# A change to a kernel

A Trainium2 kernel in raw Bass. Each change is traced through the code before it is run; then its result is given, and at the end why.

## The inputs

The reference program's inputs, by name, type and shape:

~~~text
r_dense: float32 [2048, 13]
r_sparse: int32 [2048, 26]
L0_rec_tables: float32 [26, 1250, 32]
L0_rec_lin_sparse_w: float32 [26, 1250]
L0_rec_lin_dense_w: float32 [13]
L0_rec_conv1_w: float32 [128, 676]
L0_rec_conv1_b: float32 [128]
L0_rec_conv2_w: float32 [128, 1664]
L0_rec_conv2_b: float32 [128]
L0_rec_cin_w: float32 [128, 1]
L0_rec_cin_b: float32 [1]
L0_rec_W1: float32 [845, 1024]
L0_rec_b1: float32 [1024]
L0_rec_W2: float32 [1024, 512]
L0_rec_b2: float32 [512]
L0_rec_W3: float32 [512, 256]
L0_rec_b3: float32 [256]
L0_rec_deep_w: float32 [256, 1]
L0_rec_deep_b: float32 [1]
L0_rec_bias: float32 [1]
~~~

## The kernel

This version passes the check below. Parts that the changes do not touch are left out, as marked.

~~~python
from contextlib import ExitStack
import numpy as np
import concourse.bass as bass
from concourse import mybir
F32 = mybir.dt.float32
F32R = mybir.dt.float32r
I32 = mybir.dt.int32
ALU = mybir.AluOpType
ACT = mybir.ActivationFunctionType
AX_X = mybir.AxisListType.X
P = 128
B, M, V, D, ND = 2048, 26, 1250, 32, 13
ROW = D + 1
TILES = B // P
STEP_D = 8
STEPS = D // STEP_D
Q = STEP_D // 2
COLS = STEP_D * P
CHUNK = 512
H = 64
PAIRS = M // 2
K1 = 3
NU = PAIRS + K1
F1N, F2N, F3N = 1024, 512, 256
KD = 7
DEEP_ROWS = M * ROW + ND
LAST_E = M * ROW - (KD - 1) * P
LAST_K = LAST_E + ND
GROUPS = B // CHUNK
QUARTER = P // 4
PAIR_ROWS = ((1, slice(QUARTER, 3 * QUARTER)), (0, slice(0, QUARTER)), (0, slice(3 * QUARTER, P)))
def second_of_pair(p):
    return int(QUARTER <= p < 3 * QUARTER)
ACCS = [(0, m) for m in range(F1N // P)] + [(1, m) for m in range(F2N // P)] + [(2, m) for m in range(F3N // P)]
LAYER_ROWS = (KD, F1N // P, F2N // P)
HIDDEN = (F1N + F2N) // P
assert len(ACCS) % 2 == 0
PER_GROUP = 14
PART = 16
ORDER = [3, 10, 4, 0, 7, 11, 5, 1, 8, 2, 9, 12, 6]
BY_PE = (3, 4, 7, 8, 9, 10)
assert sorted(ORDER) == list(range(PAIRS))
BY_DMA = tuple(n for n in range(PAIRS) if n not in BY_PE)
STEP_WORK = (
    ("fill", (("K", 0), ("K", 1), ("K", 2))),
    ("of_last", (9, 10, 11, 12)),
    ("fill", (("T", 0), ("D", 0), ("D", 1))),
    ("first", 0),
    ("fill", (3, 4)),
    ("of_this", (0, 1, 2)),
    ("first", 1),
    ("fill", (7, 8)),
    ("of_this", (3, 4)),
    ("fill", (9, 10)),
    ("of_this", (5, 6, 7, 8)),
)
LEFT = STEP_WORK[1][1]
SL_DEEP = 2
DEEP_PARTS = range(0, 4), range(4, KD)
SLOTS = 3
PRO_FILLS = 6
DUMPS = 2
def step_fills(sl, ahead):
    fills = [use for kind, what in STEP_WORK if kind == "fill" for use in what]
    if ahead == 0 and sl == STEPS - 1:
        fills = [use for use in fills if not is_k(use)]
    if ahead == 0 and sl >= STEPS - 2:
        fills = [use for use in fills if not is_t(use)]
    if ahead == 0 or sl != SL_DEEP:
        fills = [use for use in fills if not is_d(use)]
    return fills
def is_k(use):
    return isinstance(use, tuple) and use[0] == "K"
def is_t(use):
    return isinstance(use, tuple) and use[0] == "T"
def is_d(use):
    return isinstance(use, tuple) and use[0] == "D"
def is_product(use):
    return isinstance(use, int)
def group_of(n):
    return int(2 * ORDER[n] >= PER_GROUP)
assert all(group_of(BY_PE[i]) != group_of(BY_PE[i + 1]) for i in range(0, len(BY_PE), 2))
def fill_at(sl, use, ahead):
    return sum(len(step_fills(i, ahead)) for i in range(sl)) + step_fills(sl, ahead).index(use)
# ... lines 85 to 87 left out
    return (past + here)[len(past) + place - SLOTS]
TILE_FILLS = sum(len(step_fills(sl, 1)) for sl in range(STEPS))
assert TILE_FILLS % SLOTS == 0 and PRO_FILLS % SLOTS == 0
AHEAD = 6, 14, 20
assert AHEAD[-1] <= M
def feature_pairs():
    rows = [(k, p) for k in range(K1) for p in range(P)]
    pairs = {(0, h): (h, h) for h in range(M)}
    free = [r for r in rows if r not in pairs]
    for h in range(M):
        for m in range(h + 1, M):
            pairs[free.pop(0)] = (h, m)
    return pairs
def build(nc, table, sparse, dense_t, lin_dense, pair_a, pair_b, diag_a, diag_b, w2rows, conv1_b, conv2_b,
          cin_w, scalars, W1, b1, W2, b2, W3, b3, deep_w, select, ident_f, out):
    with ExitStack() as ctx:
        def sb(name, shape, dt=F32):
            return ctx.enter_context(nc.sbuf_tensor(name, shape, dt))
        def pb(name, shape, dt=F32):
            return ctx.enter_context(nc.psum_tensor(name, shape, dt))
        def sem(name):
            return ctx.enter_context(nc.semaphore(name))
        deep_t = sb("deep_t", [P, KD, B])
        sum1 = sb("sum1", [P, B])
        sum2 = sb("sum2", [P, B])
        lin_sum = sb("lin_sum", [P, TILES])
        idf = sb("idf", [P, P])
# ... lines 115 to 127 left out
        IDX_N = TILES * M
# ... lines 129 to 139 left out
        def sc(name, shape, dt=F32):
            return cin.enter_context(nc.sbuf_tensor(name, shape, dt))
        idx_all = sc("idx_all", [P, TILES, M], I32)
        idx_stage = sc("idx_stage", [P, M], I32)
        emb = sc("emb", [P, 2 * PER_GROUP, ROW])
        halves = sc("halves", [P, D, 2, 2, PART], F32R)
        idr = sc("idr", [P, P], F32R)
        sel = sc("sel", [P, NU, P], F32R)
        w1s = sc("w1s", [P, K1, P])
        w2s = sc("w2s", [P, PAIRS, H])
# ... lines 150 to 152 left out
        x0t = [sc(f"x0t{i}", [P, CHUNK], F32R) for i in range(STEPS)]
        xk = [sc(f"xk{i}", [P, COLS]) for i in range(2)]
        r1 = sc("r1", [P, STEPS, CHUNK])
# ... lines 156 to 166 left out
        bc = [pb(f"bc{i}", [P, COLS]) for i in range(SLOTS)]
        xn = pb("xn", [P, CHUNK])
        y2 = pb("y2", [P, CHUNK])
        x0_rows = nc.dram_tensor("x0_rows", (TILES, M * ROW, P), F32, kind="Internal").ap()
        idx_loaded = sem("idx_loaded")
        sel_loaded = sem("sel_loaded")
        w1_loaded = sem("w1_loaded")
        w2_loaded = sem("w2_loaded")
        deep_loaded = sem("deep_loaded")
# ... lines 176 to 179 left out
        w1_step = sem("w1_step")
        pads_cleared = sem("pads_cleared")
        sel_rounded = sem("sel_rounded")
        bias_summed = sem("bias_summed")
        idx_staged = sem("idx_staged")
        pool_held = sem("pool_held")
        sp_held = sem("sp_held")
        gathered = sem("gathered")
        high_made = sem("high_made")
        low_made = sem("low_made")
        lin_done = sem("lin_done")
        x0t_copied = sem("x0t_copied")
        deep_copied = sem("deep_copied")
        dumped = sem("dumped")
        spread = [sem(f"spread{i}") for i in range(len(BY_DMA))]
        filled = sem("filled")
# ... lines 196 to 200 left out
        xn_read = sem("xn_read")
        y2_read = sem("y2_read")
        r1_step = sem("r1_step")
# ... lines 204 to 215 left out
        ALL_STEPS = TILES * STEPS
        def filled_by(t, sl, use, ahead):
            return t * TILE_FILLS + (PRO_FILLS + fill_at(sl, use, ahead) + 1)
        def slot_of(sl, use, ahead):
            return fill_at(sl, use, ahead) % SLOTS
        def squared_by(s, k):
            return s * K1 + (K1 + k + 1)
        def multiplied_by(s, n):
            return s * PAIRS + (n + 1)
        def contracted_by(s, n):
            return s * PAIRS + (n + 1)
        def k_contracted_by(s, c):
            return s * 2 + (2 + c + 1)
        def product(n):
            return hp[BY_PE.index(n)] if n in BY_PE else xb[BY_DMA.index(n)]
        GATHERED = 16 * M
        FOLDS = 2
        SUMS = STEPS - 1 + FOLDS
        def part_view(i, c):
            return halves[:, c:D:2, :, i, 0:PER_GROUP].rearrange("p (s q) g m -> p s q g m", q=Q)
        def numbers(c):
            return emb[:, :, 0:D].rearrange("p (g m) (s c q) -> p c s q g m", m=PER_GROUP, c=2, q=Q)[:, c, :, :, :, :]
        def over_tiles(eng, tile):
            tile(0, True, 2)
            with eng.Fori(1, TILES - 2) as t:
                tile(t, False, 2)
            tile(TILES - 2, False, 1)
            tile(TILES - 1, False, 0)
        N_ACC = len(ACCS)
        def over_groups(eng, group):
            group(0, True, False)
            with eng.Fori(1, GROUPS - 1) as g:
                group(g, False, False)
            group(GROUPS - 1, False, True)
        X_AFTER = {F1N // P + i: range(2 * i, min(2 * i + 2, KD)) for i in range(-(-KD // 2))}
        def x_tile(k):
            return slice(0, LAST_K if k == KD - 1 else P)
        def weights_by(g, a):
            return g * (16 * N_ACC // 2) + 16 * (a // 2 + 1)
        block = ctx.enter_context(nc.Block())
        SEL_LOADED, W1_LOADED, W2_LOADED, DEEP_LOADED, END_LOADED = 48, 80, 48, 64, 112
        @block.sync
        def _(sp):
            sp.dma_start(raw_idx, sparse.rearrange("(t p) m -> p t m", p=P)).then_inc(idx_loaded, 16)
            sp.dma_start(idf[:, :], ident_f).then_inc(sel_loaded, 16)
            for i in range(2):
                half = slice(i * NU // 2, (i + 1) * NU // 2)
                sp.dma_start(hp[i][:, :].rearrange("p (u o) -> p u o", o=P), select[:, half, :]).then_inc(sel_loaded, 16)
            for dst, src in ((bias1[:, :], conv1_b.rearrange("(p o) -> p o", o=1)), (w1a, pair_a), (w1b, pair_b),
                             (da, diag_a), (db, diag_b)):
# ... lines 266 to 279 left out
            def load_weights(a):
                layer, m = ACCS[a]
                sp.dma_start(w_raw[a % 2][:, 0:LAYER_ROWS[layer], :], (W1, W2, W3)[layer][m]).then_inc(w_loaded[a % 2], 16)
            load_weights(0)
            def hold():
                sp.sem_inc(sp_held, 1)
            def dump(t):
                sp.wait_ge(deep_copied, t * 2 + 2)
                hold()
                cols = bass.ds(t * P, P)
                sp.dma_start(x0_rows[bass.ds(t, 1), 0:(KD - 1) * P, :].rearrange("t (k p) b -> p (t k) b", p=P),
                             deep_t[:, 0:KD - 1, cols]).then_inc(dumped, 16)
                sp.dma_start(x0_rows[bass.ds(t, 1), (KD - 1) * P:M * ROW, :].rearrange("t p b -> p (t b)"),
                             deep_t[0:LAST_E, KD - 1, cols]).then_inc(dumped, 16)
            def await_dump(t):
                sp.wait_ge(dumped, t * (16 * DUMPS) + 16 * DUMPS)
                hold()
            def spread_by_dma(t, sl, i):
                for f, parts in PAIR_ROWS:
                    first = (2 * ORDER[BY_DMA[i]] + f) * ROW + sl * STEP_D
                    row = x0_rows[bass.ds(t, 1), first:first + STEP_D, :].rearrange("t d b -> t (d b)")
                    sp.dma_start(xb[i][parts, :], row.to_broadcast([parts.stop - parts.start, COLS])).then_inc(spread[i], 16)
            def tile(t, is_first, ahead):
                for sl in range(STEPS):
                    s = t * STEPS + sl
                    if sl == SL_DEEP + 1 and ahead > 0:
                        dump(t + 1)
                    for i, n in enumerate(BY_DMA):
                        if not (is_first and sl == 0):
                            sp.wait_ge(contracted, contracted_by(s - 1, n))
                            hold()
                        spread_by_dma(t, sl, i)
                if ahead > 0:
                    await_dump(t + 1)
            dump(0)
            await_dump(0)
            over_tiles(sp, tile)
            sp.wait_ge(contracted, ALL_STEPS * PAIRS)
            load_weights(1)
            def deep_group(g, is_first, is_last):
                for a in range(N_ACC):
                    if not (is_last and a + 2 >= N_ACC):
# ... lines 322 to 326 left out
            sp.dma_start(out.rearrange("(g n) -> g n", n=CHUNK),
                         orow[0:32 * (GROUPS - 1) + 1:32, :]).then_inc(stored, 16)
            sp.wait_ge(stored, 16)
        @block.gpsimd
        def _(pool):
            nc.gpsimd.iota(field_base, [[0, TILES], [V, M]], base=0, channel_multiplier=0).then_inc(iota_done, 1)
            nc.gpsimd.memset(halves[:, :, :, :, :].bitcast(F32), 0.0).then_inc(pads_cleared, 1)
            nc.gpsimd.memset(emb[:, M:2 * PER_GROUP, :], 0.0).then_inc(pads_cleared, 1)
            def hold():
                pool.sem_inc(pool_held, 1)
            def stage(t):
                hold()
                nc.gpsimd.tensor_copy(idx_stage[:, :], idx_all[:, bass.ds(t, 1), :].rearrange("p a m -> p (a m)")).then_inc(idx_staged, 1)
                pool.wait_ge(idx_staged, t + 1)
                hold()
            def gather(fields):
                for m in fields:
                    nc.gpsimd.indirect_dma_start(
                        out=emb[:, m, :], out_offset=None, in_=table,
                        in_offset=bass.IndirectOffsetOnAxis(ap=idx_stage[:, m:m + 1], axis=0)).then_inc(gathered, 16)
            def make_low(t):
                pool.wait_ge(high_made, t * 2 + 2)
                for c in range(2):
                    nc.gpsimd.tensor_tensor(part_view(1, c), numbers(c), part_view(0, c), ALU.subtract).then_inc(low_made, 1)
            def add_up(t, sl, r, step, read, each, out_sum):
                s = t * STEPS + sl
                pool.wait_ge(read, s * each + each)
                if sl > 1:
                    pool.wait_ge(step, t * SUMS + (sl - 1))
                nc.gpsimd.tensor_tensor(r[:, 0, :], r[:, 0, :], r[:, sl, :], ALU.add).then_inc(step, 1)
                if sl == STEPS - 1:
                    pool.wait_ge(step, t * SUMS + (STEPS - 1))
                    nc.gpsimd.tensor_tensor(r[:, 0, 0:2 * P], r[:, 0, 0:2 * P], r[:, 0, 2 * P:4 * P], ALU.add).then_inc(step, 1)
                    pool.wait_ge(step, t * SUMS + STEPS)
                    nc.gpsimd.tensor_tensor(out_sum[:, bass.ds(t * P, P)], r[:, 0, 0:P], r[:, 0, P:2 * P], ALU.add).then_inc(step, 1)
            pool.wait_ge(idx_step, 4)
            stage(0)
            gather(range(M))
            make_low(0)
            def free_emb(t, dense_turned):
                pool.wait_ge(filled, dense_turned)
                pool.wait_ge(lin_done, t + 1)
                pool.wait_ge(low_made, t * 2 + 2)
                stage(t + 1)
            free_emb(0, 3)
            gather(range(AHEAD[2]))
            def tile(t, is_first, ahead):
                if not is_first:
                    add_up(t - 1, STEPS - 1, r2, r2_step, y2_read, 1, sum2)
                if ahead > 0:
                    gather(range(AHEAD[2], M))
                add_up(t, 1, r1, r1_step, xn_read, 2, sum1)
                if ahead > 0:
                    make_low(t + 1)
                add_up(t, 2, r1, r1_step, xn_read, 2, sum1)
                add_up(t, 1, r2, r2_step, y2_read, 1, sum2)
                if ahead > 1:
                    free_emb(t + 1, filled_by(t, SL_DEEP, ("D", 1), ahead))
                    gather(range(AHEAD[0]))
                add_up(t, 3, r1, r1_step, xn_read, 2, sum1)
                if ahead > 1:
                    gather(range(AHEAD[0], AHEAD[1]))
                add_up(t, 2, r2, r2_step, y2_read, 1, sum2)
                if ahead > 1:
                    gather(range(AHEAD[1], AHEAD[2]))
            over_tiles(pool, tile)
            add_up(TILES - 1, STEPS - 1, r2, r2_step, y2_read, 1, sum2)
        @block.vector
        def _(dve):
# ... lines 396 to 419 left out
            def sum_linear(t):
                dve.wait_ge(gathered, t * GATHERED + GATHERED)
                nc.vector.tensor_reduce(lin_sum[:, bass.ds(t, 1)], emb[:, 0:M, D], AX_X, ALU.add).then_inc(lin_done, 1)
            sum_linear(0)
            def tile(t, is_first, ahead):
                for sl in range(STEPS):
                    s = t * STEPS + sl
                    start = is_first and sl == 0
                    for n in range(PAIRS):
                        if n == 0:
                            dve.wait_ge(xk_made, s * 2 + 2)
                        if n in BY_PE:
                            dve.wait_ge(filled, filled_by(t, sl, n, ahead))
                            if not start:
                                dve.wait_ge(contracted, contracted_by(s - 1, n))
                            x = bc[slot_of(sl, n, ahead)]
                        else:
                            i = BY_DMA.index(n)
                            dve.wait_ge(spread[i], s * (16 * len(PAIR_ROWS)) + 16 * len(PAIR_ROWS))
                            x = xb[i]
                        nc.vector.tensor_tensor(product(n)[:, :], x[:, :], xk[sl % 2][:, :], ALU.mult).then_inc(multiplied, 1)
                        if n == 8 and sl == 1 and ahead > 0:
                            sum_linear(t + 1)
            over_tiles(dve, tile)
            def lower_x(g, k):
                dve.wait_ge(x_high, g * KD + (k + 1))
                rows = x_tile(k)
                nc.vector.tensor_tensor(x_lo[rows, k, :], deep_t[rows, k, bass.ds(g * CHUNK, CHUNK)], x_hi[rows, k, :],
                                        ALU.subtract).then_inc(x_low, 1)
# ... lines 449 to 468 left out
            over_groups(dve, deep_group)
        @block.tensor
        def _(pe):
            def turn_x0(slot, sl):
                for q in range(Q):
                    d = sl * STEP_D + 2 * q
                    last = nc.tensor.matmul(bc[slot][:, q * P:(q + 1) * P],
                                            halves[:, d:d + 2, :, :, :].rearrange("p c g i m -> p (c g i m)"),
                                            idr[:, :], start=True, stop=True)
                last.then_inc(filled, 1)
            def turn_deep(slot, ks):
                rows = emb[:, 0:M, :].rearrange("p m e -> p (m e)")
                for at, k in enumerate(ks):
                    n = min(P, M * ROW - k * P)
                    last = nc.tensor.transpose(bc[slot][0:n, at * P:(at + 1) * P], rows[:, k * P:k * P + n], idf[:, :])
                last.then_inc(filled, 1)
            def spread_pair(n, slot, x):
                for c in range(2):
                    first = H * c + (H // 2) * group_of(n)
                    rows = slice(first, first + H // 2)
                    last = nc.tensor.matmul(bc[slot][:, c * CHUNK:(c + 1) * CHUNK], sel[rows, ORDER[n], :], x[rows, :],
                                            start=True, stop=True)
                last.then_inc(filled, 1)
            def spread_sum(k, slot, x):
                for c in range(2):
                    rows = slice(H * c, H * c + H)
                    last = nc.tensor.matmul(bc[slot][:, c * CHUNK:(c + 1) * CHUNK], sel[rows, PAIRS + k, :], x[rows, :],
                                            start=True, stop=True)
                last.then_inc(filled, 1)
# ... lines 498 to 508 left out
            def slot_free(t, sl, use, is_first, ahead):
# ... lines 510 to 515 left out
                if is_product(held):
                    pe.wait_ge(multiplied, multiplied_by(s, held))
                elif is_k(held):
                    pe.wait_ge(squared, squared_by(s, held[1]))
                elif is_t(held):
                    pe.wait_ge(x0t_copied, s + 3)
                else:
                    pe.wait_ge(deep_copied, t * 2 + (3 + held[1]))
            def fill(t, sl, use, ahead):
                slot = slot_of(sl, use, ahead)
                s = t * STEPS + sl
                if is_product(use):
                    spread_pair(use, slot, x0t[sl])
                elif is_k(use):
                    if use[1] == 0:
                        pe.wait_ge(x0t_copied, s + 2)
                    spread_sum(use[1], slot, x0t[(sl + 1) % STEPS])
                elif is_t(use):
                    if sl == 2:
                        pe.wait_ge(low_made, t * 2 + 4)
                    turn_x0(slot, (sl + 2) % STEPS)
                else:
                    turn_deep(slot, DEEP_PARTS[use[1]])
            pe.wait_ge(sel_rounded, 3)
            pe.wait_ge(low_made, 2)
            turn_x0(0, 0)
            turn_x0(1, 1)
            turn_deep(2, range(KD))
            for k in range(K1):
                pe.wait_ge(x0t_copied, min(k + 1, 2))
                if k == 2:
                    pe.wait_ge(deep_copied, 2)
                spread_sum(k, k, x0t[0])
            pe.wait_ge(w1_step, 7)
            pe.wait_ge(squared, K1)
            contract_k(0)
# ... lines 552 to 555 left out
            def tile(t, is_first, ahead):
                for sl in range(STEPS):
                    s = t * STEPS + sl
                    start = is_first and sl == 0
                    final = ahead == 0 and sl == STEPS - 1
                    there = step_fills(sl, ahead)
                    for kind, what in STEP_WORK:
                        if kind == "fill":
                            uses = [use for use in what if use in there]
                            for use in uses:
                                if is_product(use):
                                    slot_free(t, sl, use, is_first, ahead)
                            for use in uses:
                                if not is_product(use):
                                    slot_free(t, sl, use, is_first, ahead)
                                fill(t, sl, use, ahead)
                        elif kind == "of_last" and not start:
                            for n in what:
                                pe.wait_ge(multiplied, multiplied_by(s - 1, n))
                                contract(n)
                        elif kind == "of_this":
                            if what[0] == 0 and not start:
                                pe.wait_ge(y2_read, s)
                            for n in what:
                                pe.wait_ge(multiplied, multiplied_by(s, n))
                                contract(n)
                        elif kind == "first" and not final:
                            if what == 0:
                                pe.wait_ge(squared, squared_by(s, K1 - 1))
                            pe.wait_ge(xn_read, s * 2 + (2 + what))
                            contract_k(what)
                    if final:
                        for n in LEFT:
                            pe.wait_ge(multiplied, multiplied_by(s, n))
                            contract(n)
# ... lines 591 to 628 left out
            for c in range(CHUNK // P):
                for g in range(GROUPS):
                    t = g * (CHUNK // P) + c
                    last = nc.tensor.matmul(xn[32 * g:32 * g + 1, c * P:(c + 1) * P], lin_sum[:, t:t + 1], idf[:, :],
                                            start=False, stop=True, skip_group_check=True)
            last.then_inc(out_ready, 1)
        @block.scalar
        def _(act):
            act.wait_ge(sel_loaded, SEL_LOADED)
            nc.scalar.activation(idr[:, :], idf[:, :], ACT.Copy).then_inc(sel_rounded, 1)
            for i in range(2):
                half = slice(i * NU // 2, (i + 1) * NU // 2)
                nc.scalar.activation(sel[:, half, :], hp[i][:, :].rearrange("p (u o) -> p u o", o=P), ACT.Copy).then_inc(sel_rounded, 1)
            act.wait_ge(w1_loaded, W1_LOADED)
            nc.scalar.activation(xk[0][:, 0:1], bias1[:, :], ACT.Sigmoid)
            def make_high(t):
                act.wait_ge(gathered, t * GATHERED + GATHERED)
                for c in range(2):
                    nc.scalar.activation(part_view(0, c), numbers(c), ACT.Copy).then_inc(high_made, 1)
            def copy_x0(slot, sl):
                nc.scalar.activation(x0t[sl][:, :], bc[slot][:, 0:CHUNK], ACT.Copy).then_inc(x0t_copied, 1)
            def copy_deep(slot, t, ks, at):
                cols = bass.ds(t * P, P)
                src = bc[slot][:, at * P:(at + len(ks)) * P].rearrange("p (k b) -> p k b", b=P)
                return nc.scalar.activation(deep_t[:, ks[0]:ks[-1] + 1, cols], src, ACT.Copy)
            def copy_deep_last(slot, t, at):
                cols = bass.ds(t * P, P)
                nc.scalar.activation(deep_t[0:LAST_E, KD - 1, cols], bc[slot][0:LAST_E, at * P:(at + 1) * P],
                                     ACT.Copy).then_inc(deep_copied, 1)
            def square(k, slot):
                nc.scalar.activation(sq[k][:, :], bc[slot][:, :], ACT.Square).then_inc(squared, 1)
            def read_xn(slot, sl, c):
                cols = slice(c * CHUNK, (c + 1) * CHUNK)
                nc.scalar.activation(xk[slot][0:H, cols], xn[0:H, :], ACT.Sigmoid, bias=bias1[0:H, :])
                nc.scalar.activation(xk[slot][H:P, cols], xn[0:H, :], ACT.Sigmoid, bias=bias1[0:H, :]).then_inc(xk_made, 1)
                nc.scalar.activation(r1[H * c:H * c + H, sl, :], xn[H:P, :], ACT.Sigmoid, bias=bias1[H:P, :]).then_inc(xn_read, 1)
            def read_y2(s, sl):
                act.wait_ge(contracted, s * PAIRS + PAIRS)
                nc.scalar.activation(r2[:, sl, :], y2[:, :], ACT.Sigmoid, bias=bias2[:, :]).then_inc(y2_read, 1)
            act.wait_ge(pads_cleared, 2)
            make_high(0)
            for i in range(2):
                act.wait_ge(filled, i + 1)
                copy_x0(i, i)
            act.wait_ge(filled, 3)
            act.wait_ge(w1_step, 7)
            copy_deep(2, 0, range(KD - 1), 0).then_inc(deep_copied, 1)
            copy_deep_last(2, 0, KD - 1)
            for k in range(K1):
                act.wait_ge(filled, 3 + k + 1)
                square(k, k)
            for c in range(2):
# ... lines 681 to 683 left out
            def tile(t, is_first, ahead):
                for sl in range(STEPS):
                    s = t * STEPS + sl
                    start = is_first and sl == 0
                    there = step_fills(sl, ahead)
                    for kind, what in STEP_WORK:
                        if kind == "fill":
                            for use in what:
                                if is_k(use) and use in there:
                                    act.wait_ge(filled, filled_by(t, sl, use, ahead))
                                    act.wait_ge(k_contracted, k_contracted_by(s - 1, 1))
                                    square(use[1], slot_of(sl, use, ahead))
                                if is_t(use) and use in there:
                                    act.wait_ge(filled, filled_by(t, sl, use, ahead))
                                    copy_x0(slot_of(sl, use, ahead), (sl + 2) % STEPS)
                                if is_d(use) and use in there:
                                    act.wait_ge(filled, filled_by(t, sl, use, ahead))
                                    if use[1] == 0:
                                        copy_deep(slot_of(sl, use, ahead), t + 1, DEEP_PARTS[0], 0).then_inc(deep_copied, 1)
                                    else:
                                        copy_deep(slot_of(sl, use, ahead), t + 1, DEEP_PARTS[1][:-1], 0)
                                        copy_deep_last(slot_of(sl, use, ahead), t + 1, KD - 1 - DEEP_PARTS[1][0])
                        elif kind == "of_last" and not start:
                            if sl == 1 and not is_first:
                                act.wait_ge(r2_step, t * SUMS)
                            read_y2(s - 1, (sl - 1) % STEPS)
                        elif kind == "first" and ("K", 0) in there:
                            act.wait_ge(k_contracted, k_contracted_by(s, what))
                            if what == 0:
                                act.wait_ge(multiplied, s * PAIRS + 1)
                                if sl == STEPS - 1:
                                    act.wait_ge(r1_step, (t + 1) * SUMS)
                            read_xn((sl + 1) % 2, (sl + 1) % STEPS, what)
                            if what == 1 and sl == 1 and ahead > 0:
                                make_high(t + 1)
            over_tiles(act, tile)
            def upper_x(g, k):
                rows = x_tile(k)
                nc.scalar.activation(x_hi[rows, k, :], deep_t[rows, k, bass.ds(g * CHUNK, CHUNK)],
                                     ACT.Copy).then_inc(x_high, 1)
# ... lines 724 to 761 left out
def kernel(r_dense, r_sparse, L0_rec_tables, L0_rec_lin_sparse_w, L0_rec_lin_dense_w, L0_rec_conv1_w,
# ... lines 763 to 770 left out
    w1t = np.concatenate([conv1.T, np.zeros((1, P), np.float32)])
    row_a = np.full((P, K1), M * M)
    row_b = np.full((P, K1), M * M)
    select = np.zeros((2, 2, 2, PART, NU, P), np.float32)
    for (k, p), (h, m) in feature_pairs().items():
        row_a[p, k] = h * M + m
        if m != h:
            row_b[p, k] = m * M + h
        for field in (h, m):
            select[:, field // PER_GROUP, :, field % PER_GROUP, PAIRS + k, p] = 1
    for j in range(PAIRS):
        for p in range(P):
            field = 2 * j + second_of_pair(p)
            select[:, field // PER_GROUP, :, field % PER_GROUP, j, p] = 1
    by_field = conv1.reshape(P, M, M)
    by_pair = f(L0_rec_conv2_w)[H:].reshape(H, H, PAIRS, 2)
    w2 = np.stack([by_pair[:, p % H, :, second_of_pair(p)].T for p in range(P)])
# ... lines 788 to 790 left out
    def by_tile(w):
        return w.reshape(-1, P, w.shape[1] // P, P).transpose(2, 1, 0, 3)
    ins = {
# ... lines 794 to 798 left out
        "scalars": np.tile(np.concatenate([f(L0_rec_cin_b), f(L0_rec_deep_b), f(L0_rec_bias)]), (P, 1)),
        "W1": by_tile(deep1), "b1": f(L0_rec_b1).reshape(-1, P).T, "W2": by_tile(f(L0_rec_W2)), "b2": f(L0_rec_b2).reshape(-1, P).T, "W3": by_tile(f(L0_rec_W3)),
        "b3": f(L0_rec_b3).reshape(-1, P).T, "deep_w": f(L0_rec_deep_w).reshape(-1, P).T,
        "select": select.reshape(P, NU, P), "ident_f": np.eye(P, dtype=np.float32),
    }
    nc = _bacc.Bacc("TRN2", target_bir_lowering=False, num_devices=1)
    arrays, args = {}, []
    for name, a in ins.items():
        a = np.ascontiguousarray(a)
        arrays[name] = a
        args.append(nc.dram_tensor(name, a.shape, _mybir.dt.from_np(a.dtype), kind="ExternalInput").ap())
    args.append(nc.dram_tensor("result", (B,), _mybir.dt.float32, kind="ExternalOutput").ap())
# ... lines 811 to 814 left out
~~~

## The check

Each version is built for the chip and then run in the instruction-level simulator with its race detector on. The run must end, and the outputs must be finite and agree with the reference within bounds. A version can fail by a data race, a semaphore race, a deadlock, NaN or inf, wrong values, a read of memory that it has not written, or a refusal by the build. The simulator fills memory that was never written with NaN and refuses most reads of bytes that still belong to an earlier tile.

## Change 1, to the kernel above

~~~diff
--- before.py
+++ after.py
@@ -35,28 +35,26 @@
 LAYER_ROWS = (KD, F1N // P, F2N // P)
 HIDDEN = (F1N + F2N) // P
 assert len(ACCS) % 2 == 0
-PER_GROUP = 14
-PART = 16
-ORDER = [3, 10, 4, 0, 7, 11, 5, 1, 8, 2, 9, 12, 6]
-BY_PE = (3, 4, 7, 8, 9, 10)
+PER_GROUP = 16
+ORDER = [0, 1, 2, 3, 8, 4, 5, 9, 6, 7, 10, 11, 12]
+BY_PE = (3, 4, 6, 7, 9, 10)
 assert sorted(ORDER) == list(range(PAIRS))
 BY_DMA = tuple(n for n in range(PAIRS) if n not in BY_PE)
 STEP_WORK = (
     ("fill", (("K", 0), ("K", 1), ("K", 2))),
-    ("of_last", (9, 10, 11, 12)),
-    ("fill", (("T", 0), ("D", 0), ("D", 1))),
+    ("of_last", (8, 9, 10, 11, 12)),
+    ("fill", (("D", 0), ("D", 1), ("D", 2))),
+    ("fill", (3, 4)),
     ("first", 0),
-    ("fill", (3, 4)),
     ("of_this", (0, 1, 2)),
+    ("fill", (6, 7)),
     ("first", 1),
-    ("fill", (7, 8)),
-    ("of_this", (3, 4)),
     ("fill", (9, 10)),
-    ("of_this", (5, 6, 7, 8)),
+    ("of_this", (3, 4, 5, 6, 7)),
 )
 LEFT = STEP_WORK[1][1]
-SL_DEEP = 2
-DEEP_PARTS = range(0, 4), range(4, KD)
+SL_DEEP = 1
+DEEP_PARTS = range(0, 3), range(3, 5), range(5, KD)
 SLOTS = 3
 PRO_FILLS = 6
 DUMPS = 2
@@ -64,15 +62,11 @@
     fills = [use for kind, what in STEP_WORK if kind == "fill" for use in what]
     if ahead == 0 and sl == STEPS - 1:
         fills = [use for use in fills if not is_k(use)]
-    if ahead == 0 and sl >= STEPS - 2:
-        fills = [use for use in fills if not is_t(use)]
     if ahead == 0 or sl != SL_DEEP:
         fills = [use for use in fills if not is_d(use)]
     return fills
 def is_k(use):
     return isinstance(use, tuple) and use[0] == "K"
-def is_t(use):
-    return isinstance(use, tuple) and use[0] == "T"
 def is_d(use):
     return isinstance(use, tuple) and use[0] == "D"
 def is_product(use):
@@ -88,8 +82,9 @@
     return (past + here)[len(past) + place - SLOTS]
 TILE_FILLS = sum(len(step_fills(sl, 1)) for sl in range(STEPS))
 assert TILE_FILLS % SLOTS == 0 and PRO_FILLS % SLOTS == 0
-AHEAD = 6, 14, 20
+AHEAD = 6, 15, 23
 assert AHEAD[-1] <= M
+ROW_LOADS = 4
 def feature_pairs():
     rows = [(k, p) for k in range(K1) for p in range(P)]
     pairs = {(0, h): (h, h) for h in range(M)}
@@ -99,7 +94,7 @@
             pairs[free.pop(0)] = (h, m)
     return pairs
 def build(nc, table, sparse, dense_t, lin_dense, pair_a, pair_b, diag_a, diag_b, w2rows, conv1_b, conv2_b,
-          cin_w, scalars, W1, b1, W2, b2, W3, b3, deep_w, select, ident_f, out):
+          cin_w, scalars, W1, b1, W2, b2, W3, b3, deep_w, select, low_rows, ident_f, out):
     with ExitStack() as ctx:
         def sb(name, shape, dt=F32):
             return ctx.enter_context(nc.sbuf_tensor(name, shape, dt))
@@ -141,9 +136,10 @@
             return cin.enter_context(nc.sbuf_tensor(name, shape, dt))
         idx_all = sc("idx_all", [P, TILES, M], I32)
         idx_stage = sc("idx_stage", [P, M], I32)
-        emb = sc("emb", [P, 2 * PER_GROUP, ROW])
-        halves = sc("halves", [P, D, 2, 2, PART], F32R)
-        idr = sc("idr", [P, P], F32R)
+        emb = sc("emb", [P, M, ROW])
+        low_of = sc("low_of", [P, 1])
+        x0_raw = [sc(f"x0_raw{i}", [P, CHUNK]) for i in range(2)]
+        x0_high = sc("x0_high", [P, CHUNK], F32R)
         sel = sc("sel", [P, NU, P], F32R)
         w1s = sc("w1s", [P, K1, P])
         w2s = sc("w2s", [P, PAIRS, H])
@@ -169,6 +165,7 @@
         y2 = pb("y2", [P, CHUNK])
         x0_rows = nc.dram_tensor("x0_rows", (TILES, M * ROW, P), F32, kind="Internal").ap()
         idx_loaded = sem("idx_loaded")
+        ident_loaded = sem("ident_loaded")
         sel_loaded = sem("sel_loaded")
         w1_loaded = sem("w1_loaded")
         w2_loaded = sem("w2_loaded")
@@ -185,10 +182,10 @@
         pool_held = sem("pool_held")
         sp_held = sem("sp_held")
         gathered = sem("gathered")
-        high_made = sem("high_made")
-        low_made = sem("low_made")
         lin_done = sem("lin_done")
-        x0t_copied = sem("x0t_copied")
+        x0_loaded = sem("x0_loaded")
+        x0_rounded = sem("x0_rounded")
+        x0t_made = sem("x0t_made")
         deep_copied = sem("deep_copied")
         dumped = sem("dumped")
         spread = [sem(f"spread{i}") for i in range(len(BY_DMA))]
@@ -229,12 +226,9 @@
         def product(n):
             return hp[BY_PE.index(n)] if n in BY_PE else xb[BY_DMA.index(n)]
         GATHERED = 16 * M
+        DEEP_N = len(DEEP_PARTS)
         FOLDS = 2
         SUMS = STEPS - 1 + FOLDS
-        def part_view(i, c):
-            return halves[:, c:D:2, :, i, 0:PER_GROUP].rearrange("p (s q) g m -> p s q g m", q=Q)
-        def numbers(c):
-            return emb[:, :, 0:D].rearrange("p (g m) (s c q) -> p c s q g m", m=PER_GROUP, c=2, q=Q)[:, c, :, :, :, :]
         def over_tiles(eng, tile):
             tile(0, True, 2)
             with eng.Fori(1, TILES - 2) as t:
@@ -253,11 +247,12 @@
         def weights_by(g, a):
             return g * (16 * N_ACC // 2) + 16 * (a // 2 + 1)
         block = ctx.enter_context(nc.Block())
-        SEL_LOADED, W1_LOADED, W2_LOADED, DEEP_LOADED, END_LOADED = 48, 80, 48, 64, 112
+        IDENT_LOADED, SEL_LOADED, W1_LOADED, W2_LOADED, DEEP_LOADED, END_LOADED = 32, 32, 80, 48, 64, 112
         @block.sync
         def _(sp):
             sp.dma_start(raw_idx, sparse.rearrange("(t p) m -> p t m", p=P)).then_inc(idx_loaded, 16)
-            sp.dma_start(idf[:, :], ident_f).then_inc(sel_loaded, 16)
+            sp.dma_start(idf[:, :], ident_f).then_inc(ident_loaded, 16)
+            sp.dma_start(low_of[:, :], low_rows).then_inc(ident_loaded, 16)
             for i in range(2):
                 half = slice(i * NU // 2, (i + 1) * NU // 2)
                 sp.dma_start(hp[i][:, :].rearrange("p (u o) -> p u o", o=P), select[:, half, :]).then_inc(sel_loaded, 16)
@@ -284,7 +279,7 @@
             def hold():
                 sp.sem_inc(sp_held, 1)
             def dump(t):
-                sp.wait_ge(deep_copied, t * 2 + 2)
+                sp.wait_ge(deep_copied, t * DEEP_N + DEEP_N)
                 hold()
                 cols = bass.ds(t * P, P)
                 sp.dma_start(x0_rows[bass.ds(t, 1), 0:(KD - 1) * P, :].rearrange("t (k p) b -> p (t k) b", p=P),
@@ -294,6 +289,14 @@
             def await_dump(t):
                 sp.wait_ge(dumped, t * (16 * DUMPS) + 16 * DUMPS)
                 hold()
+            def load_rows(t, sl):
+                for c in range(2):
+                    first = sl * STEP_D + c * Q
+                    rows = x0_rows[bass.ds(t, 1), :, :].rearrange("t (m e) b -> (t m) e b", e=ROW)
+                    src = rows[:, first:first + Q, :].rearrange("m d b -> m (d b)")
+                    for half in range(2):
+                        start = H * c + half
+                        sp.dma_start(x0_raw[sl % 2][start:start + 2 * M:2, :], src).then_inc(x0_loaded, 16)
             def spread_by_dma(t, sl, i):
                 for f, parts in PAIR_ROWS:
                     first = (2 * ORDER[BY_DMA[i]] + f) * ROW + sl * STEP_D
@@ -302,17 +305,24 @@
             def tile(t, is_first, ahead):
                 for sl in range(STEPS):
                     s = t * STEPS + sl
-                    if sl == SL_DEEP + 1 and ahead > 0:
-                        dump(t + 1)
                     for i, n in enumerate(BY_DMA):
                         if not (is_first and sl == 0):
                             sp.wait_ge(contracted, contracted_by(s - 1, n))
                             hold()
                         spread_by_dma(t, sl, i)
-                if ahead > 0:
-                    await_dump(t + 1)
+                    if sl == SL_DEEP + 1 and ahead > 0:
+                        await_dump(t + 1)
+                    if sl < 2 or ahead > 0:
+                        sp.wait_ge(x0t_made, s + 1)
+                        hold()
+                        load_rows(t + (sl + 2) // STEPS, (sl + 2) % STEPS)
+                    if sl == SL_DEEP and ahead > 0:
+                        dump(t + 1)
             dump(0)
             await_dump(0)
+            sp.wait_ge(pads_cleared, 2)
+            for sl in range(2):
+                load_rows(0, sl)
             over_tiles(sp, tile)
             sp.wait_ge(contracted, ALL_STEPS * PAIRS)
             load_weights(1)
@@ -330,8 +340,8 @@
         @block.gpsimd
         def _(pool):
             nc.gpsimd.iota(field_base, [[0, TILES], [V, M]], base=0, channel_multiplier=0).then_inc(iota_done, 1)
-            nc.gpsimd.memset(halves[:, :, :, :, :].bitcast(F32), 0.0).then_inc(pads_cleared, 1)
-            nc.gpsimd.memset(emb[:, M:2 * PER_GROUP, :], 0.0).then_inc(pads_cleared, 1)
+            for x in x0_raw:
+                nc.gpsimd.memset(x[:, :], 0.0).then_inc(pads_cleared, 1)
             def hold():
                 pool.sem_inc(pool_held, 1)
             def stage(t):
@@ -344,10 +354,10 @@
                     nc.gpsimd.indirect_dma_start(
                         out=emb[:, m, :], out_offset=None, in_=table,
                         in_offset=bass.IndirectOffsetOnAxis(ap=idx_stage[:, m:m + 1], axis=0)).then_inc(gathered, 16)
-            def make_low(t):
-                pool.wait_ge(high_made, t * 2 + 2)
-                for c in range(2):
-                    nc.gpsimd.tensor_tensor(part_view(1, c), numbers(c), part_view(0, c), ALU.subtract).then_inc(low_made, 1)
+            def make_x0t(s, sl):
+                pool.wait_ge(x0_rounded, s + 1)
+                nc.gpsimd.scalar_tensor_tensor(x0t[sl][:, :], x0_raw[sl % 2][:, :], low_of[:, :], x0_high[:, :],
+                                               ALU.mult, ALU.add).then_inc(x0t_made, 1)
             def add_up(t, sl, r, step, read, each, out_sum):
                 s = t * STEPS + sl
                 pool.wait_ge(read, s * each + each)
@@ -362,30 +372,41 @@
             pool.wait_ge(idx_step, 4)
             stage(0)
             gather(range(M))
-            make_low(0)
             def free_emb(t, dense_turned):
                 pool.wait_ge(filled, dense_turned)
                 pool.wait_ge(lin_done, t + 1)
-                pool.wait_ge(low_made, t * 2 + 2)
                 stage(t + 1)
-            free_emb(0, 3)
+            pool.wait_ge(ident_loaded, IDENT_LOADED)
+            for sl in range(2):
+                make_x0t(sl, sl)
+            free_emb(0, DEEP_N)
             gather(range(AHEAD[2]))
             def tile(t, is_first, ahead):
+                def next_x0t(sl):
+                    s = t * STEPS + sl
+                    if sl >= 2:
+                        pool.wait_ge(filled, filled_by(t, sl - 2, BY_PE[-1], ahead))
+                    elif not is_first:
+                        pool.wait_ge(filled, filled_by(t - 1, sl + 2, BY_PE[-1], 1))
+                    if sl < 2 or ahead > 0:
+                        make_x0t(s + 2, (sl + 2) % STEPS)
+                if ahead > 0:
+                    gather(range(AHEAD[2], M))
                 if not is_first:
                     add_up(t - 1, STEPS - 1, r2, r2_step, y2_read, 1, sum2)
-                if ahead > 0:
-                    gather(range(AHEAD[2], M))
+                next_x0t(0)
                 add_up(t, 1, r1, r1_step, xn_read, 2, sum1)
-                if ahead > 0:
-                    make_low(t + 1)
+                next_x0t(1)
+                if ahead > 1:
+                    free_emb(t + 1, filled_by(t, SL_DEEP, ("D", DEEP_N - 1), ahead))
+                    gather(range(AHEAD[0]))
                 add_up(t, 2, r1, r1_step, xn_read, 2, sum1)
                 add_up(t, 1, r2, r2_step, y2_read, 1, sum2)
-                if ahead > 1:
-                    free_emb(t + 1, filled_by(t, SL_DEEP, ("D", 1), ahead))
-                    gather(range(AHEAD[0]))
-                add_up(t, 3, r1, r1_step, xn_read, 2, sum1)
+                next_x0t(2)
                 if ahead > 1:
                     gather(range(AHEAD[0], AHEAD[1]))
+                add_up(t, 3, r1, r1_step, xn_read, 2, sum1)
+                next_x0t(3)
                 add_up(t, 2, r2, r2_step, y2_read, 1, sum2)
                 if ahead > 1:
                     gather(range(AHEAD[1], AHEAD[2]))
@@ -438,7 +459,7 @@
                             dve.wait_ge(spread[i], s * (16 * len(PAIR_ROWS)) + 16 * len(PAIR_ROWS))
                             x = xb[i]
                         nc.vector.tensor_tensor(product(n)[:, :], x[:, :], xk[sl % 2][:, :], ALU.mult).then_inc(multiplied, 1)
-                        if n == 8 and sl == 1 and ahead > 0:
+                        if n == 3 and sl == SL_DEEP and ahead > 0:
                             sum_linear(t + 1)
             over_tiles(dve, tile)
             def lower_x(g, k):
@@ -469,15 +490,8 @@
             over_groups(dve, deep_group)
         @block.tensor
         def _(pe):
-            def turn_x0(slot, sl):
-                for q in range(Q):
-                    d = sl * STEP_D + 2 * q
-                    last = nc.tensor.matmul(bc[slot][:, q * P:(q + 1) * P],
-                                            halves[:, d:d + 2, :, :, :].rearrange("p c g i m -> p (c g i m)"),
-                                            idr[:, :], start=True, stop=True)
-                last.then_inc(filled, 1)
             def turn_deep(slot, ks):
-                rows = emb[:, 0:M, :].rearrange("p m e -> p (m e)")
+                rows = emb[:, :, :].rearrange("p m e -> p (m e)")
                 for at, k in enumerate(ks):
                     n = min(P, M * ROW - k * P)
                     last = nc.tensor.transpose(bc[slot][0:n, at * P:(at + 1) * P], rows[:, k * P:k * P + n], idf[:, :])
@@ -517,10 +531,8 @@
                     pe.wait_ge(multiplied, multiplied_by(s, held))
                 elif is_k(held):
                     pe.wait_ge(squared, squared_by(s, held[1]))
-                elif is_t(held):
-                    pe.wait_ge(x0t_copied, s + 3)
                 else:
-                    pe.wait_ge(deep_copied, t * 2 + (3 + held[1]))
+                    pe.wait_ge(deep_copied, t * DEEP_N + (DEEP_N + held[1] + 1))
             def fill(t, sl, use, ahead):
                 slot = slot_of(sl, use, ahead)
                 s = t * STEPS + sl
@@ -528,23 +540,20 @@
                     spread_pair(use, slot, x0t[sl])
                 elif is_k(use):
                     if use[1] == 0:
-                        pe.wait_ge(x0t_copied, s + 2)
+                        pe.wait_ge(x0t_made, s + 2)
                     spread_sum(use[1], slot, x0t[(sl + 1) % STEPS])
-                elif is_t(use):
-                    if sl == 2:
-                        pe.wait_ge(low_made, t * 2 + 4)
-                    turn_x0(slot, (sl + 2) % STEPS)
                 else:
+                    if use[1] == 0:
+                        pe.wait_ge(gathered, t * GATHERED + 2 * GATHERED)
                     turn_deep(slot, DEEP_PARTS[use[1]])
-            pe.wait_ge(sel_rounded, 3)
-            pe.wait_ge(low_made, 2)
-            turn_x0(0, 0)
-            turn_x0(1, 1)
-            turn_deep(2, range(KD))
+            pe.wait_ge(ident_loaded, IDENT_LOADED)
+            pe.wait_ge(gathered, GATHERED)
+            for i, ks in enumerate(DEEP_PARTS):
+                turn_deep(i, ks)
+            pe.wait_ge(sel_rounded, 2)
+            pe.wait_ge(x0t_made, 1)
             for k in range(K1):
-                pe.wait_ge(x0t_copied, min(k + 1, 2))
-                if k == 2:
-                    pe.wait_ge(deep_copied, 2)
+                pe.wait_ge(deep_copied, k + 1)
                 spread_sum(k, k, x0t[0])
             pe.wait_ge(w1_step, 7)
             pe.wait_ge(squared, K1)
@@ -635,18 +644,16 @@
         @block.scalar
         def _(act):
             act.wait_ge(sel_loaded, SEL_LOADED)
-            nc.scalar.activation(idr[:, :], idf[:, :], ACT.Copy).then_inc(sel_rounded, 1)
             for i in range(2):
                 half = slice(i * NU // 2, (i + 1) * NU // 2)
                 nc.scalar.activation(sel[:, half, :], hp[i][:, :].rearrange("p (u o) -> p u o", o=P), ACT.Copy).then_inc(sel_rounded, 1)
             act.wait_ge(w1_loaded, W1_LOADED)
             nc.scalar.activation(xk[0][:, 0:1], bias1[:, :], ACT.Sigmoid)
-            def make_high(t):
-                act.wait_ge(gathered, t * GATHERED + GATHERED)
-                for c in range(2):
-                    nc.scalar.activation(part_view(0, c), numbers(c), ACT.Copy).then_inc(high_made, 1)
-            def copy_x0(slot, sl):
-                nc.scalar.activation(x0t[sl][:, :], bc[slot][:, 0:CHUNK], ACT.Copy).then_inc(x0t_copied, 1)
+            def round_x0(s, sl, is_first=False):
+                act.wait_ge(x0_loaded, s * (16 * ROW_LOADS) + 16 * ROW_LOADS)
+                if not is_first:
+                    act.wait_ge(x0t_made, s)
+                nc.scalar.activation(x0_high[:, :], x0_raw[sl % 2][:, :], ACT.Copy).then_inc(x0_rounded, 1)
             def copy_deep(slot, t, ks, at):
                 cols = bass.ds(t * P, P)
                 src = bc[slot][:, at * P:(at + len(ks)) * P].rearrange("p (k b) -> p k b", b=P)
@@ -655,6 +662,13 @@
                 cols = bass.ds(t * P, P)
                 nc.scalar.activation(deep_t[0:LAST_E, KD - 1, cols], bc[slot][0:LAST_E, at * P:(at + 1) * P],
                                      ACT.Copy).then_inc(deep_copied, 1)
+            def turned_deep(slot, t, part):
+                ks = DEEP_PARTS[part]
+                if part < DEEP_N - 1:
+                    copy_deep(slot, t, ks, 0).then_inc(deep_copied, 1)
+                else:
+                    copy_deep(slot, t, ks[:-1], 0)
+                    copy_deep_last(slot, t, len(ks) - 1)
             def square(k, slot):
                 nc.scalar.activation(sq[k][:, :], bc[slot][:, :], ACT.Square).then_inc(squared, 1)
             def read_xn(slot, sl, c):
@@ -665,15 +679,13 @@
             def read_y2(s, sl):
                 act.wait_ge(contracted, s * PAIRS + PAIRS)
                 nc.scalar.activation(r2[:, sl, :], y2[:, :], ACT.Sigmoid, bias=bias2[:, :]).then_inc(y2_read, 1)
-            act.wait_ge(pads_cleared, 2)
-            make_high(0)
-            for i in range(2):
+            act.wait_ge(filled, 1)
+            act.wait_ge(w1_step, 7)
+            for i in range(DEEP_N):
                 act.wait_ge(filled, i + 1)
-                copy_x0(i, i)
-            act.wait_ge(filled, 3)
-            act.wait_ge(w1_step, 7)
-            copy_deep(2, 0, range(KD - 1), 0).then_inc(deep_copied, 1)
-            copy_deep_last(2, 0, KD - 1)
+                turned_deep(i, 0, i)
+            round_x0(0, 0, True)
+            round_x0(1, 1)
             for k in range(K1):
                 act.wait_ge(filled, 3 + k + 1)
                 square(k, k)
@@ -693,16 +705,9 @@
                                     act.wait_ge(filled, filled_by(t, sl, use, ahead))
                                     act.wait_ge(k_contracted, k_contracted_by(s - 1, 1))
                                     square(use[1], slot_of(sl, use, ahead))
-                                if is_t(use) and use in there:
-                                    act.wait_ge(filled, filled_by(t, sl, use, ahead))
-                                    copy_x0(slot_of(sl, use, ahead), (sl + 2) % STEPS)
                                 if is_d(use) and use in there:
                                     act.wait_ge(filled, filled_by(t, sl, use, ahead))
-                                    if use[1] == 0:
-                                        copy_deep(slot_of(sl, use, ahead), t + 1, DEEP_PARTS[0], 0).then_inc(deep_copied, 1)
-                                    else:
-                                        copy_deep(slot_of(sl, use, ahead), t + 1, DEEP_PARTS[1][:-1], 0)
-                                        copy_deep_last(slot_of(sl, use, ahead), t + 1, KD - 1 - DEEP_PARTS[1][0])
+                                    turned_deep(slot_of(sl, use, ahead), t + 1, use[1])
                         elif kind == "of_last" and not start:
                             if sl == 1 and not is_first:
                                 act.wait_ge(r2_step, t * SUMS)
@@ -714,8 +719,8 @@
                                 if sl == STEPS - 1:
                                     act.wait_ge(r1_step, (t + 1) * SUMS)
                             read_xn((sl + 1) % 2, (sl + 1) % STEPS, what)
-                            if what == 1 and sl == 1 and ahead > 0:
-                                make_high(t + 1)
+                            if what == 0 and (sl < 2 or ahead > 0):
+                                round_x0(s + 2, sl % 2)
             over_tiles(act, tile)
             def upper_x(g, k):
                 rows = x_tile(k)
@@ -771,17 +776,17 @@
     w1t = np.concatenate([conv1.T, np.zeros((1, P), np.float32)])
     row_a = np.full((P, K1), M * M)
     row_b = np.full((P, K1), M * M)
-    select = np.zeros((2, 2, 2, PART, NU, P), np.float32)
+    select = np.zeros((2, 2, PER_GROUP, 2, NU, P), np.float32)
     for (k, p), (h, m) in feature_pairs().items():
         row_a[p, k] = h * M + m
         if m != h:
             row_b[p, k] = m * M + h
         for field in (h, m):
-            select[:, field // PER_GROUP, :, field % PER_GROUP, PAIRS + k, p] = 1
+            select[:, field // PER_GROUP, field % PER_GROUP, :, PAIRS + k, p] = (1, -1)
     for j in range(PAIRS):
         for p in range(P):
             field = 2 * j + second_of_pair(p)
-            select[:, field // PER_GROUP, :, field % PER_GROUP, j, p] = 1
+            select[:, field // PER_GROUP, field % PER_GROUP, :, j, p] = (1, -1)
     by_field = conv1.reshape(P, M, M)
     by_pair = f(L0_rec_conv2_w)[H:].reshape(H, H, PAIRS, 2)
     w2 = np.stack([by_pair[:, p % H, :, second_of_pair(p)].T for p in range(P)])
@@ -799,7 +804,8 @@
         "scalars": np.tile(np.concatenate([f(L0_rec_cin_b), f(L0_rec_deep_b), f(L0_rec_bias)]), (P, 1)),
         "W1": by_tile(deep1), "b1": f(L0_rec_b1).reshape(-1, P).T, "W2": by_tile(f(L0_rec_W2)), "b2": f(L0_rec_b2).reshape(-1, P).T, "W3": by_tile(f(L0_rec_W3)),
         "b3": f(L0_rec_b3).reshape(-1, P).T, "deep_w": f(L0_rec_deep_w).reshape(-1, P).T,
-        "select": select.reshape(P, NU, P), "ident_f": np.eye(P, dtype=np.float32),
+        "select": select.reshape(P, NU, P), "low_rows": np.tile(np.float32([[0], [-1]]), (P // 2, 1)),
+        "ident_f": np.eye(P, dtype=np.float32),
     }
     nc = _bacc.Bacc("TRN2", target_bir_lowering=False, num_devices=1)
     arrays, args = {}, []
~~~

### Trace

1. Hunks in order.
- Constants: `PER_GROUP` 16, new `ORDER`, `BY_PE`, `STEP_WORK`; `SL_DEEP` 1, three `DEEP_PARTS`, `AHEAD` 6, 15, 23, `ROW_LOADS` 4; T fills gone.
- Buffers: `emb` [P, 26, 33]; `halves` and `idr` gone; `low_of`, two `x0_raw`, one `x0_high` added.
- Semaphores: `ident_loaded`, `x0_loaded`, `x0_rounded`, `x0t_made` added; `high_made`, `low_made`, `x0t_copied` removed.
- SP: identity split from selectors; `load_rows`; dump moved to `SL_DEEP`, its await one step later.
- Pool: memsets of `x0_raw`, `make_x0t`, `next_x0t`, reordered gathers.
- DVE: `sum_linear` after n == 3.
- PE: prologue with three deep turns, new waits.
- ACT: `round_x0`, `turned_deep`.
- Host: `select` interleaved with (1, -1), `low_rows`.

2. Is the new layout arithmetically right? Field m goes to partitions `H * c + half + 2 * m`. The select axes are (c, group, 16, 2), giving 64c + 32(m // 16) + 2(m % 16) + i = 64c + 2m + i, the same partition. Even rows hold 0·raw + high; odd rows hold high − raw, the negative of the low part, and the selector has −1 there. The sum is high + low. The last row is 65 + 50 = 115, inside 128. Partitions 52..63 and 116..127 are zeroed by the memsets, and SP waits `pads_cleared` 2 before loading. `low_of` is [0, -1] tiled 64 times, [128, 1]. Layout closes.

3. Do the groups match the pairs? `ORDER[3], [4]` = 3, 8; `[6], [7]` = 5, 9; `[9], [10]` = 7, 10. With `2 * ORDER[n] >= 16` the groups alternate 0, 1 and the assertion holds. Each 32-row slice contains both fields of its pair. Contractions per step are 0..2, 3..7 and 8..12, all thirteen.

4. Fill counts: nine per step (three K, six products), plus three D at step 1, is 39, a multiple of 3. The prologue has three turns and three sums, `PRO_FILLS` 6. `spread_sum(k, k, ...)` waits `deep_copied` k + 1, and ACT copies slot k with increment k + 1. Part 2 has two copies with the increment on the second; ScalarE's queue is strict FIFO, and this is the form of `copy_deep` followed by `copy_deep_last`. The largest turn is three blocks of 128 columns, inside the slot. The body of `slot_free` is partly left out; its printed D wait, t·3 + 3 + part + 1, gives 4, 5, 6 at t = 0, matching the copies for tile 1.

5. Space: 3696 + 8192 + 512 = 12400 bytes go; 3432 + 4 + 4096 + 2048 = 9580 come. Shrinkage. PSUM is unchanged.

6. Is the new Pool instruction legal? `scalar_tensor_tensor` reads `x0_raw`, `low_of`, `x0_high` and writes `x0t`, all SBUF, so the ban on GpSimd in PSUM is not touched. Whether Pool carries this opcode, the Trainium skill does not say; that stays a residual risk. `low_of` is covered on Pool by `pool.wait_ge(ident_loaded, IDENT_LOADED)`, both DMAs totalling 32. PE waits for the same total before using `idf`. The selectors are two DMAs, 32, and ACT waits for 32.

7. Is there a cycle of waits? Tile 0, step 0: K needs `x0t_made` 2, made in the prologue. SP waits `x0t_made` 1 and loads step 2; ACT's `round_x0(2, 0)` waits for loads totalling 192 and `x0t_made` 2; Pool's `next_x0t(0)` makes 3, which PE wants at step 1. At step 1, SP waits `x0t_made` 2, loads step 3, then dumps tile 1 after `deep_copied` 6, produced in PE's step 1. At step 2, SP awaits that dump before loading tile 1's rows. Pool makes 4 before `free_emb(1, ...)`, and PE wants 4 at step 2. `next_x0t(2)` makes 5 after y2_read 2, which comes at step 2; PE wants 5 at step 3. `next_x0t(3)` makes 6 before Pool waits y2_read 4 in the next tile. The middle tile repeats with offsets of 4. In the last tile only steps 0 and 1 load and make, giving the last two steps. No cycle.

8. Are `x0_raw` and `x0_high` safe against overwriting? SP loads buffer s % 2 again only after `x0t_made` s + 1, and Pool's read at s follows ACT's rounding. ACT's next rounding waits `x0t_made` s before touching the single `x0_high`. `x0t[sl]` is rewritten after the last product fill that reads it. These close, provided the load count itself tells which load landed.

9. Does `x0_loaded` tell that? The prologue issues `for sl in range(2): load_rows(0, sl)` with no wait between. Each call starts four DMAs, each `.then_inc(x0_loaded, 16)`: 8 DMAs in flight, 128 in all. ACT's first `round_x0(0, 0, True)` waits `0 * 64 + 64` = 64. Increments from the four DMAs of step 1 can supply part of that 64 while a DMA of step 0 is outstanding. One issuing queue does not help: the Trainium skill's DMA page on bandwidth and descriptors says completion is not FIFO per issuing engine, and that two in-flight DMAs sharing a semaphore let a partial threshold pass early. It asks for one semaphore per in-flight slot. There are two slots here and one semaphore.

10. Does anything else order it before ACT reads? ACT waits only `x0_loaded`, since `is_first` skips `x0t_made`. SP has already issued both loads before any rounding is needed. In steady state it recurs: after `x0t_made` 1, SP loads step 2 into buffer 0, while step 1's load may still be outstanding; `round_x0(1, 1)` waits 128 and step 2's increments can help reach it. ACT also waits `x0t_made` 1 there, which is exactly SP's release, so it orders nothing between the loads. The fault stands at the first trip.

11. Do other DMA counters have this shape? `spread[i]` is one semaphore per buffer, with `contracted` between uses. `dumped` is awaited before the next dump. `gathered` for tile 1 begins after `filled` 3, itself after PE's `gathered` 416. `w_loaded[a % 2]` is split by slot. Only `x0_loaded` mixes two outstanding batches with a partial threshold.

12. Weighing: arithmetic, slots, space and progress close. The ambiguous wait on `x0_loaded` exists on every schedule because both batches are issued with nothing between them. The stale read of `x0_raw[0]` is its consequence and depends on timing. The Pool opcode is a smaller risk. The forecast is a semaphore race, met at ACT's first wait for 64.

Verdict before the run: it fails with a semaphore race (chance of passing: 6 in 100).

### Result

The version was refused by the build.

~~~text
ValueError: I-1349: Engine Pool is invalid for TensorScalarPtr instruction. Must be DVE. A scalar_tensor_tensor runs only on the Vector engine (DVE), and the compiler refuses the program. Use nc.vector.scalar_tensor_tensor
  line 817, in kernel: build(nc, *args)
  line 340, in build: @block.gpsimd
  line 381, in _: make_x0t(sl, sl)
  line 359, in make_x0t: nc.gpsimd.scalar_tensor_tensor(x0t[sl][:, :], x0_raw[sl % 2][:, :], low_of[:, :], x0_high[:, :],
~~~

## Trying a fix

Step 6 left the Pool opcode open, and the message settles it: `nc.gpsimd.scalar_tensor_tensor` in `make_x0t` becomes a TensorScalarPtr instruction, which is refused on Pool. Pool already runs `tensor_tensor`. Steps 9 and 10 found a second fault, the shared `x0_loaded`; it needs one semaphore per buffer.

~~~diff
--- before.py
+++ after.py
@@ -138,5 +138,5 @@
         idx_stage = sc("idx_stage", [P, M], I32)
         emb = sc("emb", [P, M, ROW])
-        low_of = sc("low_of", [P, 1])
+        low_of = sc("low_of", [P, CHUNK])
         x0_raw = [sc(f"x0_raw{i}", [P, CHUNK]) for i in range(2)]
         x0_high = sc("x0_high", [P, CHUNK], F32R)
@@ -184,5 +184,6 @@
         gathered = sem("gathered")
         lin_done = sem("lin_done")
-        x0_loaded = sem("x0_loaded")
+        x0_loaded = [sem(f"x0_loaded{i}") for i in range(2)]
+        x0_masked = sem("x0_masked")
         x0_rounded = sem("x0_rounded")
         x0t_made = sem("x0t_made")
@@ -297,5 +298,5 @@
                     for half in range(2):
                         start = H * c + half
-                        sp.dma_start(x0_raw[sl % 2][start:start + 2 * M:2, :], src).then_inc(x0_loaded, 16)
+                        sp.dma_start(x0_raw[sl % 2][start:start + 2 * M:2, :], src).then_inc(x0_loaded[sl % 2], 16)
             def spread_by_dma(t, sl, i):
                 for f, parts in PAIR_ROWS:
@@ -357,6 +358,8 @@
             def make_x0t(s, sl):
                 pool.wait_ge(x0_rounded, s + 1)
-                nc.gpsimd.scalar_tensor_tensor(x0t[sl][:, :], x0_raw[sl % 2][:, :], low_of[:, :], x0_high[:, :],
-                                               ALU.mult, ALU.add).then_inc(x0t_made, 1)
+                raw = x0_raw[sl % 2]
+                nc.gpsimd.tensor_tensor(raw[:, :], raw[:, :], low_of[:, :], ALU.mult).then_inc(x0_masked, 1)
+                pool.wait_ge(x0_masked, s + 1)
+                nc.gpsimd.tensor_tensor(x0t[sl][:, :], raw[:, :], x0_high[:, :], ALU.add).then_inc(x0t_made, 1)
             def add_up(t, sl, r, step, read, each, out_sum):
                 s = t * STEPS + sl
@@ -651,5 +654,5 @@
             nc.scalar.activation(xk[0][:, 0:1], bias1[:, :], ACT.Sigmoid)
             def round_x0(s, sl, is_first=False):
-                act.wait_ge(x0_loaded, s * (16 * ROW_LOADS) + 16 * ROW_LOADS)
+                act.wait_ge(x0_loaded[sl % 2], s * (8 * ROW_LOADS) + 8 * ROW_LOADS * (2 - sl % 2))
                 if not is_first:
                     act.wait_ge(x0t_made, s)
@@ -805,5 +808,5 @@
         "W1": by_tile(deep1), "b1": f(L0_rec_b1).reshape(-1, P).T, "W2": by_tile(f(L0_rec_W2)), "b2": f(L0_rec_b2).reshape(-1, P).T, "W3": by_tile(f(L0_rec_W3)),
         "b3": f(L0_rec_b3).reshape(-1, P).T, "deep_w": f(L0_rec_deep_w).reshape(-1, P).T,
-        "select": select.reshape(P, NU, P), "low_rows": np.tile(np.float32([[0], [-1]]), (P // 2, 1)),
+        "select": select.reshape(P, NU, P), "low_rows": np.tile(np.float32([[0], [-1]]), (P // 2, CHUNK)),
         "ident_f": np.eye(P, dtype=np.float32),
     }
~~~

Two Pool `tensor_tensor` instructions with a wait between them give the same sum; the product overwrites `x0_raw` only after `x0_rounded`, and SP reloads only after `x0t_made`. `low_of` grows by 2044 bytes, within the 2820 saved. Each buffer now counts 64 per load: 64, 64, 128, 128 for steps 0 to 3, and a reload follows the earlier wait. Left-out lines and the new order of Pool's work remain the risk. Chance of passing: 77 in 100.

The patched version passed the check.

The patch cures the refusal: the masked product and the sum stay on Pool as two `tensor_tensor` instructions. It gives up the fused form, at one more instruction and wait per step and 2044 more bytes per partition for `low_of`. The split of `x0_loaded` passed along with it, so no run tested the race or its cure alone. The check passed; the patched version was not run on a chip.

## Why change 1 failed

The rule comes from the build's message: `scalar_tensor_tensor` runs only on the Vector engine, whatever memory its operands lie in. Before the change `make_low` used Pool only for a subtraction with `tensor_tensor`, which the build accepts there.

The second fault was seen in the code but not shown by a run, since the build stopped first. Step 9 takes its rule from the Trainium skill's page on DMA bandwidth and descriptors. Loads in flight together may share a semaphore when the wait is for their full total, as with `ident_loaded`. A wait for part of the total races when an increment that it does not count is ordered neither after the wait nor after the increments that it counts. One semaphore per buffer is one cure; holding the next load back until the wait has passed would be another. The old kernel had no such loads, because its `x0t` tiles were copied from PSUM.

On a chip. The build refuses this version, so no program exists and nothing reaches a chip.

The trace in hindsight. Step 6 checked that the operands lie in SBUF and left the opcode as "a residual risk"; step 12 then ranked it below a race, although a refusal by the build comes before any simulated wait. The printed code gave a warning: the change puts on Pool a form with a [P, 1] scalar operand that none of the printed Pool code of the passing kernel uses.

Steps 9 and 10 reason soundly about a separate flaw that the build's refusal kept from being run. In the patched version `x0_loaded[sl % 2]` counts each buffer alone. A buffer is reloaded only after `x0t_made` s + 1, which follows ScalarE's wait on the earlier load, so no later increment can help to meet that wait.

To carry over. When a change puts on an engine an instruction form that the passing kernel does not run there, such as `scalar_tensor_tensor` on Pool in place of `tensor_tensor`, settle whether that engine takes the opcode, not only where its operands lie. Settle it before forecasting a race in the same version, since a refusal by the build comes before any run.
